# Transposed-column copies, value and router projections split by chunk, and a reordered value product in the attention loop

A Trainium2 kernel in raw Bass, reviewed for correctness before it was run.

## The reference

~~~python
import numpy as np
import jax
import jax.numpy as jnp
def _softmax(x, axis=-1):
    return jax.nn.softmax(x, axis=axis)
def _gelu(x):
    return jax.nn.gelu(x, approximate=True)
def _silu(x):
    return jax.nn.silu(x)
def _sigmoid(x):
    return jax.nn.sigmoid(x)
def _layernorm(x, axis=-1, eps=1e-05):
    m = jnp.mean(x, axis=axis, keepdims=True)
    v = jnp.var(x, axis=axis, keepdims=True)
    return (x - m) / jnp.sqrt(v + eps)
def _scatter_add(tgt, idx, src, axis=0):
    return tgt.at[idx].add(src)
def _segment_sum(src, seg, n):
    return jax.ops.segment_sum(src, seg, n)
kernel_name = 'mk_prb_d1_jaxref_r8_58ccf2'
def setup_inputs(seed: int=0):
    np.random.seed(seed)
    _w = jnp.asarray
    def _L0_attn_setup():
        import jax, jax.numpy as jnp
        import numpy as np
        B, S, D = (2, 256, 256)
        N_HEADS, N_KV_HEADS = (16, 4)
        HEAD_DIM = D // N_HEADS
        def _apply_rope(xh, positions):
            Dh = xh.shape[-1]
            half = Dh // 2
            freqs = 1.0 / 10000.0 ** (jnp.arange(half, dtype=jnp.float32) / half)
            angles = positions[:, None].astype(jnp.float32) * freqs[None, :]
            cos, sin = (jnp.cos(angles), jnp.sin(angles))
            xp = xh.reshape(*xh.shape[:-1], half, 2)
            x0, x1 = (xp[..., 0], xp[..., 1])
            r0 = x0 * cos - x1 * sin
            r1 = x0 * sin + x1 * cos
            return jnp.stack([r0, r1], axis=-1).reshape(xh.shape)
        key = jax.random.key(seed)
        ks = jax.random.split(key, 5)
        x = jax.random.normal(ks[0], (B, S, D), dtype=jnp.float32)
        W_q = jax.random.normal(ks[1], (D, D), dtype=jnp.float32) * 0.02
        W_k = jax.random.normal(ks[2], (D, N_KV_HEADS * HEAD_DIM), dtype=jnp.float32) * 0.02
        W_v = jax.random.normal(ks[3], (D, N_KV_HEADS * HEAD_DIM), dtype=jnp.float32) * 0.02
        W_o = jax.random.normal(ks[4], (D, D), dtype=jnp.float32) * 0.02
        return {'x': x, 'W_q': W_q, 'W_k': W_k, 'W_v': W_v, 'W_o': W_o}
    _L0_attn_in = _L0_attn_setup()
    def _L0_ffn_setup():
        import jax, jax.numpy as jnp
        import numpy as np
        NUM_EXPERTS = 8
        TOP_K = 2
        HIDDEN = 256
        INTER = 256
        SWIGLU_LIMIT = 7.0
        BATCH, SEQ = (4, 256)
        key = jax.random.key(seed)
        k0, k1, k2, k3, k4 = jax.random.split(key, 5)
        x = jax.random.normal(k0, (BATCH, SEQ, HIDDEN), jnp.float32)
        Wr = jax.random.normal(k1, (HIDDEN, NUM_EXPERTS), jnp.float32) * 0.02
        Wg = jax.random.normal(k2, (NUM_EXPERTS, HIDDEN, INTER), jnp.float32) * 0.02
        Wu = jax.random.normal(k3, (NUM_EXPERTS, HIDDEN, INTER), jnp.float32) * 0.02
        Wd = jax.random.normal(k4, (NUM_EXPERTS, INTER, HIDDEN), jnp.float32) * 0.02
        return {'hidden_states': x, 'Wr': Wr, 'Wg': Wg, 'Wu': Wu, 'Wd': Wd}
    _L0_ffn_in = _L0_ffn_setup()
    _d = {'L0_attn_x': _L0_attn_in['x'], 'L0_attn_W_q': _L0_attn_in['W_q'], 'L0_attn_W_k': _L0_attn_in['W_k'], 'L0_attn_W_v': _L0_attn_in['W_v'], 'L0_attn_W_o': _L0_attn_in['W_o'], 'L0_ffn_Wr': _L0_ffn_in['Wr'], 'L0_ffn_Wg': _L0_ffn_in['Wg'], 'L0_ffn_Wu': _L0_ffn_in['Wu'], 'L0_ffn_Wd': _L0_ffn_in['Wd']}
    _x0 = _d['L0_attn_x']
    _d['L0_attn_x'] = jax.random.normal(jax.random.fold_in(jax.random.key(seed), 1), (2, 1024, 256), dtype=_x0.dtype)
    del _x0
    return _d
def reference(L0_attn_x, L0_attn_W_q, L0_attn_W_k, L0_attn_W_v, L0_attn_W_o, L0_ffn_Wr, L0_ffn_Wg, L0_ffn_Wu, L0_ffn_Wd):
    def _L0_attn_ref(x, W_q, W_k, W_v, W_o):
        import jax, jax.numpy as jnp
        import numpy as np
        B, S, D = (2, 256, 256)
        N_HEADS, N_KV_HEADS = (16, 4)
        HEAD_DIM = D // N_HEADS
        def _apply_rope(xh, positions):
            Dh = xh.shape[-1]
            half = Dh // 2
            freqs = 1.0 / 10000.0 ** (jnp.arange(half, dtype=jnp.float32) / half)
            angles = positions[:, None].astype(jnp.float32) * freqs[None, :]
            cos, sin = (jnp.cos(angles), jnp.sin(angles))
            xp = xh.reshape(*xh.shape[:-1], half, 2)
            x0, x1 = (xp[..., 0], xp[..., 1])
            r0 = x0 * cos - x1 * sin
            r1 = x0 * sin + x1 * cos
            return jnp.stack([r0, r1], axis=-1).reshape(xh.shape)
        b, s, d = x.shape
        positions = jnp.arange(s)
        rep = N_HEADS // N_KV_HEADS
        Q = (x @ W_q).reshape(b, s, N_HEADS, HEAD_DIM).transpose(0, 2, 1, 3)
        K = (x @ W_k).reshape(b, s, N_KV_HEADS, HEAD_DIM).transpose(0, 2, 1, 3)
        V = (x @ W_v).reshape(b, s, N_KV_HEADS, HEAD_DIM).transpose(0, 2, 1, 3)
        Qr = _apply_rope(Q, positions)
        K_rep = jnp.tile(K, (1, rep, 1, 1))
        V_rep = jnp.tile(V, (1, rep, 1, 1))
        Kr = _apply_rope(K_rep, positions)
        scores = jnp.einsum('bhqd,bhkd->bhqk', Qr, Kr) / HEAD_DIM ** 0.5
        weights = jax.nn.softmax(scores, axis=-1)
        out = jnp.einsum('bhqk,bhkd->bhqd', weights, V_rep)
        out = out.transpose(0, 2, 1, 3).reshape(b, s, d)
        return out @ W_o
    def _L0_ffn_ref(hidden_states, Wr, Wg, Wu, Wd):
        import jax, jax.numpy as jnp
        import numpy as np
        NUM_EXPERTS = 8
        TOP_K = 2
        HIDDEN = 256
        INTER = 256
        SWIGLU_LIMIT = 7.0
        BATCH, SEQ = (4, 256)
        router_logits = jnp.einsum('bsh,he->bse', hidden_states, Wr)
        topk_logits, selected = jax.lax.top_k(router_logits, TOP_K)
        router_probs = jax.nn.softmax(topk_logits, axis=-1)
        out = jnp.zeros_like(hidden_states)
        for e in range(NUM_EXPERTS):
            w_e = jnp.where(selected == e, router_probs, 0.0).sum(axis=-1, keepdims=True)
            g = jnp.einsum('bsh,hi->bsi', hidden_states, Wg[e])
            g = jnp.clip(jax.nn.silu(g), -SWIGLU_LIMIT, SWIGLU_LIMIT)
            u = jnp.einsum('bsh,hi->bsi', hidden_states, Wu[e])
            h = jnp.einsum('bsi,ih->bsh', g * u, Wd[e])
            out = out + h * w_e
        return out
    x = L0_attn_x
    xn = _layernorm(x, axis=-1)
    x = x + _L0_attn_ref(xn, L0_attn_W_q, L0_attn_W_k, L0_attn_W_v, L0_attn_W_o) + _L0_ffn_ref(xn, L0_ffn_Wr, L0_ffn_Wg, L0_ffn_Wu, L0_ffn_Wd)
    return x
_drawn_inputs = setup_inputs
def setup_inputs(seed=0):
    import zlib
    import numpy as np
    out = dict(_drawn_inputs(seed))
    spreads = {}
    factors = {'L0_attn_W_q': 8.0,
     'L0_attn_W_k': 8.0,
     'L0_attn_W_v': 8.0,
     'L0_attn_W_o': 8.0,
     'L0_ffn_Wr': 5.458,
     'L0_ffn_Wg': 4.736,
     'L0_ffn_Wu': 4.683,
     'L0_ffn_Wd': 4.686}
    for name, (base, spread) in spreads.items():
        noise = np.random.default_rng([zlib.crc32(name.encode()), seed]).standard_normal(out[name].shape)
        drawn = base * np.exp(spread * noise) if base else spread * noise
        out[name] = jnp.asarray(drawn.astype(out[name].dtype))
    for name, factor in factors.items():
        out[name] = (out[name] * factor).astype(out[name].dtype)
    return out
~~~

## The kernel before

This version passed the check below.

Parts that the change does not touch are left out, as marked.

~~~python
import math
from contextlib import ExitStack
import numpy as np
import concourse.bass as bass
from concourse import mybir
F32 = mybir.dt.float32
F32R = mybir.dt.float32r
BF16 = mybir.dt.bfloat16
I32 = mybir.dt.int32
U32 = mybir.dt.uint32
ALU = mybir.AluOpType
ACT = mybir.ActivationFunctionType
X_AXIS = mybir.AxisListType.X
P = 128
HD = 16
LN_EPS = 1e-5
CLAMP = 7.0
FAR = 3.0e38
def build(nc, x, w_q, w_k, w_v, w_o, w_r, w_g, w_u, w_d, cos_t, sin_t, out):
    B, S, D = x.shape
    C = D // P
    NH = w_q.shape[1] // HD
    KV = w_k.shape[1] // HD
    R = NH // KV
    E, _, F = w_g.shape
    NT = B * S // P
    ST_T = S // P
    G = B * KV
    HALF = S // 2
    KT = S // P
    QT = HALF // P
    TB = 4
    STACK = 4 * HD
    QUART = HALF // 2
    NB = 4
    KCOLS = HALF + QUART
    SLOTS = 2 * NT + E - 1
    STEPS = R // 2 * QT
    NI = 4 * STEPS
    NTAKEN = 3 * STEPS
    NV = KV * HD + E
    SW = SLOTS + SLOTS % 2
# ... lines 43 to 46 left out
    q_hl = nc.dram_tensor("q_hl", [B, NH, 2 * HD, S], F32, kind="Internal").ap()
    k_hl = nc.dram_tensor("k_hl", [B, 2, 2, KV * HD, 2 * HALF], F32, kind="Internal").ap()
    xn_d = nc.dram_tensor("xn_d", [NT * P, D], F32, kind="Internal").ap()
    rows_out = nc.dram_tensor("rows_out", [SLOTS * P, D], F32, kind="Internal").ap()
    with ExitStack() as ctx:
        def sb(name, shape, dt=F32):
            return ctx.enter_context(nc.sbuf_tensor(name, shape, dt))
        def sem(name):
            return ctx.enter_context(nc.semaphore(name))
# ... lines 56 to 58 left out
        KC = KV // 2
# ... lines 60 to 156 left out
        bank = [ctx.enter_context(nc.psum_tensor(f"bank{i}", [P, 1024], F32)) for i in range(4)]
# ... lines 158 to 252 left out
        BLOCKS = 2 * B
        PARTS = [(k, m) for b in range(B) for k, m in ((2 * b, 2), (2 * b + 1, 2), (2 * b, 0), (2 * b, 1), (2 * b + 1, 0), (2 * b + 1, 1))]
        NP = len(PARTS)
        VECTOR_COS = (3, 5, 7, 9, 11)
        AHEAD = 2
        PART_SLOTS = (2, 4, 6, 8, 10, 12, 14, 16, 20, 24, 28, 32)
        KEYS_LOAD, FIRST_LOAD, SECOND_LOAD = 11, 12, 16
        LATE_LOADS = {22: (0,), 25: (1,), 28: (2, 3), 30: (4, 5)}
# ... lines 261 to 268 left out
        JOBS = [(0, 0), (0, 1), (0, 2), (2, 2), (2, 0), (2, 1), (1, 0), (1, 1), (3, 0), (3, 1)]
        COPIES = [(0, 0), (0, 1), (0, 2), (1, 2), (2, 0), (2, 1), (2, 2), (3, 2), (1, 0), (1, 1), (3, 0), (3, 1)]
# ... lines 271 to 278 left out
        FIRST_SHARED, SHARED = 16, 21
# ... lines 280 to 296 left out
        def _(sp):
            for k in range(2 * B):
                sp.dma_start(xs[:, k * TB:(k + 1) * TB, :], xt[:, k * TB:(k + 1) * TB, :]).then_inc(x_loaded[k], 16)
            wo_rows = w_o.rearrange("(r c s d) n -> r s d c n", r=R, s=2, d=HD)
            with sp.Fori(0, E) as e:
# ... lines 302 to 334 left out
            def load_ka(g, p):
                for half in range(2):
                    for j in range(2):
                        low, high = 2 * HD * j, STACK + 2 * HD * j
                        sp.dma_start(ka[p][low:low + 2 * HD, half, :].bitcast(F32),
                                     twice(g, j, half, slice(QUART, KCOLS))).then_inc(ka_loaded[p], 16)
                        sp.dma_start(ka[p][high:high + 2 * HD, half, :].bitcast(F32),
                                     twice(g, j, half, slice(0, HALF))).then_inc(ka_loaded[p], 16)
            def load_kb(g, p):
                for half in range(2):
                    for j in range(4):
                        sp.dma_start(kb[p][2 * HD * j:2 * HD * (j + 1), half, :].bitcast(F32),
                                     twice(g, j % 2, half, slice(HALF - P, 2 * HALF - P))).then_inc(kb_loaded[p], 16)
            def load_m(i):
                for n in range(4):
# ... lines 350 to 407 left out
        def _(pool):
# ... lines 409 to 417 left out
            pool.memset(eps[:, :], LN_EPS).then_inc(pool_made, 1)
            pool.memset(wvr[:, :, NV:], 0.0).then_inc(pool_made, 1)
            pool.iota(expert_no[:, :, :], pattern=[[0, 2 * NT], [1, E]], base=0, channel_multiplier=0,
                      allow_small_or_imprecise_dtypes=True).then_inc(pool_made, 1)
            pool.iota(limit[:, :, :], pattern=[[0, E], [P, NT]], base=0, channel_multiplier=0,
                      allow_small_or_imprecise_dtypes=True).then_inc(pool_made, 1)
            pool.iota(slot_no[:, :, :], pattern=[[1, SLOTS], [0, E]], base=0, channel_multiplier=0,
                      allow_small_or_imprecise_dtypes=True).then_inc(pool_made, 1)
            pool.iota(tile_first[:, :, :], pattern=[[0, 2], [P, NT], [0, 2]], base=0, channel_multiplier=0,
                      allow_small_or_imprecise_dtypes=True).then_inc(pool_made, 1)
            pool.iota(row_no[:, :], pattern=[[1, P]], base=0, channel_multiplier=0,
                      allow_small_or_imprecise_dtypes=True).then_inc(pool_made, 1)
            pool.iota(slot_row[:, :], pattern=[[1, SW]], base=0, channel_multiplier=0,
                      allow_small_or_imprecise_dtypes=True).then_inc(pool_made, 1)
            pool.memset(within[:, :, 1:], 1.0).then_inc(pool_made, 1)
            pool.memset(within[:, :, 0:1], 0.0).then_inc(pool_made, 1)
            pool.memset(starts[:, 0:1], 0.0).then_inc(pool_made, 1)
            pool.iota(partition_no[:, :], pattern=[[0, 1]], base=0, channel_multiplier=1,
                      allow_small_or_imprecise_dtypes=True).then_inc(pool_made, 1)
            for p in range(2):
                pool.memset(v_st[p][:, :, HD + 1:], 0.0).then_inc(pool_made, 1)
# ... lines 439 to 473 left out
            for t in range(4, SLOTS):
# ... lines 475 to 478 left out
                if t == 6:
                    times_cos(2)
                if part_at(t - 5) is not None and part_at(t - 5) + AHEAD < NP:
                    q = part_at(t - 5) + AHEAD
                    if q >= 3:
# ... lines 484 to 501 left out
                for k in range(2):
                    pool.tensor_scalar(y_got[k][:, :], y_got[k][:, :], gate[:, k, t:t + 1], None,
                                       ALU.mult).then_inc(mix, 1)
                pool.wait_ge(mix, 4 * t + 2)
                pool.tensor_tensor(y_got[0][:, :], y_got[0][:, :], y_got[1][:, :], ALU.add).then_inc(mix, 1)
                pool.wait_ge(mix, 4 * t + 3)
                pool.tensor_tensor(xs[:, t, :], xs[:, t, :], y_got[0][:, :], ALU.add).then_inc(mix, 1)
                pool.wait_ge(mix, 4 * t + 4)
            MIX_UNITS = 12
            for u in range(2 * G - 1):
                g, h = u // 2, u % 2
                pool.wait_ge(rden_ready, u + 1)
                if g % 2 == 0 and g:
                    pool.wait_ge(attn_ready, g - 1 + h)
                pool.tensor_tensor(side(o_n[h], g % 2), side(o_q, 0),
                                   rden[:, :].unsqueeze(2).to_broadcast([P, HALF // 32, HD]), ALU.mult).then_inc(divided, 1)
                if u < MIX_UNITS:
                    for t in range(u * NT // MIX_UNITS, (u + 1) * NT // MIX_UNITS):
                        mix_tile(t)
                if g % 2 and g < G - 1:
                    pool.wait_ge(attn_ready, g + h)
                    q0 = g // KV * S + h * HALF
                    pool.tensor_copy(attn_t[:, g % KV // 2, q0:q0 + HALF], o_t[h]).then_inc(o_t_free, 1)
                if h and g < G - 2:
                    pool.wait_ge(products_done, 2 * KT * (g + 1))
                    stage_v(g + 2, g % 2)
        @block.scalar
        def _(act):
            def by_chunk(w):
                return w.rearrange("(c p) n -> p c n", p=P)
            act.dma_start(wvr[:, :, 0:KV * HD], by_chunk(w_v)).then_inc(small_loaded, 16)
            act.dma_start(wvr[:, :, KV * HD:NV], by_chunk(w_r)).then_inc(small_loaded, 16)
            act.dma_start(wqk[:, :, 0:NH * HD], by_chunk(w_q)).then_inc(small_loaded, 16)
            act.dma_start(wqk[:, :, NH * HD:], by_chunk(w_k)).then_inc(small_loaded, 16)
            act.dma_start(cos_s[:, :], cos_t).then_inc(small_loaded, 16)
            act.dma_start(sin_s[:, :], sin_t).then_inc(small_loaded, 16)
            def copy_columns(k):
                for c in range(C):
                    act.wait_ge(tr_ready, C * k + c + 1)
                    act.activation(xn_t[k][:, c, :], tr_ps[c], ACT.Copy).then_inc(xn_t_ready, 1)
                act.wait_ge(xn_ready, 2 * (k + 1))
                act.dma_start(xn_d[k * TB * P:(k + 1) * TB * P, :].rearrange("(t p) d -> p t d", p=P),
                              xn[:, k * TB:(k + 1) * TB, :]).then_inc(xn_stored, 16)
            act.wait_ge(pool_made, 7)
            for k in range(2 * B):
                act.wait_ge(stats_ready, k + 1)
                act.activation(std[k % 2][:, :], mean_var[k % 2][:, :, 1], ACT.Sqrt, bias=eps[:, 0:1]).then_inc(std_ready, 1)
                act.wait_ge(shift_ready, k + 1)
                for j in range(TB // 2, TB):
                    last = act.activation(xn[:, k * TB + j, :], xs[:, k * TB + j, :], ACT.Identity,
                                          bias=neg_shift[k % 2][:, j:j + 1], scale=rstd[k % 2][:, j:j + 1])
                last.then_inc(xn_ready, 1)
                if k:
                    copy_columns(k - 1)
            copy_columns(2 * B - 1)
            act.wait_ge(diff_ready, 1)
            act.activation(gate_t[:, 1, :], gate_t[:, 0, :], ACT.Exp).then_inc(gate_exp, 1)
            def copy_projected(k, m):
                act.wait_ge(pj_ready, made(k, 2))
                if m < 2:
                    act.wait_ge(pj_ready, made(k, 1))
                    act.activation(projected(k, m), pj_ps[k, m], ACT.Copy).then_inc(pj_copied, 1)
                else:
                    rows_k = slice(KV * HD * (k % 2), KV * HD * (k % 2 + 1))
                    act.activation(projected(k, m)[0:KV * HD, :], pj_ps[k - k % 2, m][rows_k, :], ACT.Copy).then_inc(pj_copied, 1)
            expert_reg = act.alloc_register("act_expert")
            def take_weights(t):
                act.reg_load(expert_reg, slot_ei[0:1, bass.ds(t, 1)])
                e = act.snap(expert_reg, min_val=0, max_val=E - 1)
                act.activation(w_now[t % 2].rearrange("p c n -> p (c n)"),
                               wgu[:, e, :, :].rearrange("p c n -> p (c n)"), ACT.Copy).then_inc(weights_ready, 1)
            for k, m in COPIES[0:4]:
                copy_projected(k, m)
            act.wait_ge(hot_tile_ready, 1)
            act.activation(in_tile[:, :, 1, :], hot_tile, ACT.Copy, scale=partition_no[:, 0:1]).then_inc(in_tile_ready, 1)
            for k, m in COPIES[4:8]:
                copy_projected(k, m)
            act.wait_ge(experts_known, 1)
            act.wait_ge(experts_loaded, 16 * 3 * C * E)
            take_weights(0)
            def high_part(q):
                n = q % NB
                act.wait_ge(rope_done, q + 1)
                if q >= NB:
                    act.wait_ge(qk_stored[n], stored_before(q))
                act.activation(rope_hi[n][:, :], rope_a[n][:, :], ACT.Copy).then_inc(hi_ready, 1)
            def take_gain(v, k):
                act.wait_ge(mx_scored, scored(v, 4 * k))
                act.activation(gain[k % 2], max_bank(v, 4 * k), ACT.Relu).then_inc(gain_ready, 1)
            def first_gains(steps):
                for n in steps:
                    take_gain(n // STEPS, n % STEPS)
            def expert(t, i, last=False, beside=()):
                if not last:
                    act.wait_ge(xt_ready, t + 2)
                    act.activation(rows_t[1 - i].rearrange("p c n -> p (c n)"), xt_ps[1 - i],
                                   ACT.Copy).then_inc(rows_t_ready, 1)
                act.wait_ge(gu_ready, t + 1)
                act.activation(act_g[i], gu_ps[i][:, 0:F], ACT.Silu).then_inc(silu_ready, 1)
# ... lines 601 to 606 left out
            act.activation(rows_t[0].rearrange("p c n -> p (c n)"), xt_ps[0],
                           ACT.Copy).then_inc(rows_t_ready, 1)
            take_weights(1)
            def store_y(t, i):
                act.wait_ge(y_copied, t + 1)
                act.dma_start(rows_out[bass.ts(t, P), :], y_s[i]).then_inc(y_stored[i], 16)
            for t in range(SLOTS):
# ... lines 614 to 619 left out
                if t >= 3:
                    store_y(t - 3, (t - 3) % 4)
                if part_at(t - 1) is not None and part_at(t - 1) + AHEAD - 1 < NP:
                    high_part(part_at(t - 1) + AHEAD - 1)
            store_y(SLOTS - 3, (SLOTS - 3) % 4)
            def exps(u, first=False, ahead=True):
                for kt in range(KT):
                    s = KT * u + kt
# ... lines 628 to 633 left out
                    if ahead:
                        take_gain(u + 2, kt)
            exps(0, True)
            for u in range(1, 2 * G):
                exps(u, ahead=u < 2 * G - 2)
        @block.vector
        def _(dve):
            dve.sem_inc(o_free, 1)
            for b in range(B):
                for h in range(2):
                    k = 2 * b + h
                    t0 = b * ST_T + h * TB
                    N_LN = 2
                    dve.wait_ge(x_loaded[k], 16)
                    if k >= 2:
                        dve.wait_ge(xn_ready, 2 * (k - 1))
                    for j in range(1 if k >= 2 else 0, TB):
                        last = nc.vector.bn_stats(stats[h][:, j, :], xs[:, t0 + j, :])
                    last.then_inc(dve_ln, 1)
                    dve.wait_ge(dve_ln, N_LN * k + 1)
                    for j in range(TB):
                        last = nc.vector.bn_aggr(mean_var[h][:, j, :], stats[h][:, j, :])
                    last.then_inc(stats_ready, 1)
                    if 1 <= k < 2 * B - 1:
                        dve.wait_ge(x_loaded[k + 1], 16)
                        if k >= 2:
                            dve.wait_ge(xn_ready, 2 * (k - 1))
                        nc.vector.bn_stats(stats[1 - h][:, 0, :], xs[:, t0 + TB, :])
                    dve.wait_ge(std_ready, k + 1)
                    nc.vector.reciprocal(rstd[h][:, :], std[h][:, :]).then_inc(dve_ln, 1)
                    dve.wait_ge(dve_ln, N_LN * k + 2)
                    dve.wait_ge(stats_ready, k + 1)
                    nc.vector.scalar_tensor_tensor(neg_shift[h][:, :], mean_var[h][:, :, 0], -1.0, rstd[h][:, :],
                                                   ALU.mult, ALU.mult).then_inc(shift_ready, 1)
                    for j in range(TB // 2):
                        last = nc.vector.tensor_scalar(xn[:, t0 + j, :], xs[:, t0 + j, :], mean_var[h][:, j, 0:1],
                                                       rstd[h][:, j:j + 1], ALU.subtract, ALU.mult)
                    last.then_inc(xn_ready, 1)
            for b in range(B):
                for h in range(2):
                    k = 2 * b + h
                    t0 = b * ST_T + h * TB
                    dve.wait_ge(vr_ready, k + 1)
                    vr = vr_ps[k].rearrange("p (t n) -> p t n", t=TB)
                    nc.vector.tensor_copy(logits[:, t0:t0 + TB, :], vr[:, :, KV * HD:NV]).then_inc(vr_taken, 1)
                    nc.vector.tensor_copy(v_all[:, t0:t0 + TB, :], vr[:, :, 0:KV * HD]).then_inc(vr_taken, 1)
            n_route = [0]
            def link(ins):
# ... lines 682 to 723 left out
            dve.wait_ge(xn_stored, 16 * 2 * B)
            dve.wait_ge(tr_ready, C * 2 * B)
            def in_pairs(a):
                return a.rearrange("p n (a b) -> p n a b", b=2)
# ... lines 728 to 810 left out
            def join_maxima(v, h):
                dve.wait_ge(mx_taken, taken(v + 1, 0))
                nc.vector.tensor_reduce(neg_mx[:, :], mx[h][:, :, :], X_AXIS, ALU.max, negate=True).then_inc(neg_mx_ready, 1)
            def split_maxima(v, h):
                neg = neg_mx[:, :].rearrange("p (s n) -> p s n", s=2)
# ... lines 816 to 828 left out
            def first_max(n):
# ... lines 830 to 832 left out
                take_low(v, v, k)
                if v and k == 0:
                    turn_maxima(0, 0)
                if k == STEPS - 1:
# ... lines 837 to 877 left out
            def group(g, p, first=False):
                for h in range(2):
                    u = 2 * g + h
                    begun = first and h == 0
                    for k in range(STEPS):
                        if k == 0 and not begun:
                            join_maxima(u + 1, 1 - h)
                        take_a(u + 2, h, k)
                        if k == STEPS - 2 and p == h and not begun:
                            turn_back(g - 1 + h, 1 - h)
                        take_high(u + 2, h, k)
                        if k == 0 and not begun:
                            invert_sums(u - 1)
                            split_maxima(u + 1, 1 - h)
                        take_low(u + 2, h, k)
                        if k == 0:
                            turn_maxima(u + 1, 1 - h)
                    turn_output(u, first and h == 0)
            for g in range(G - 1):
                group(g, g % 2, first=g == 0)
# ... lines 898 to 907 left out
                    nc.vector.tensor_tensor(fin[t % 4], wo_ps[t % 3][:, 0:D], xs[:, t, :], ALU.add).then_inc(fin_ready, 1)
            dve.wait_ge(mix, 4 * NT)
            finish(0)
            turn_output(u)
            invert_sums(u)
            dve.wait_ge(divided, u + 1)
            nc.vector.transpose(attn_t[:, KC - 1, (B - 1) * S:(B - 1) * S + HALF], o_n[0]).then_inc(attn_ready, 1)
            finish(1)
            turn_output(u + 1)
            invert_sums(u + 1)
            dve.wait_ge(rden_ready, u + 2)
            nc.vector.tensor_tensor(side(o_n[1], 1), side(o_q, 0),
                                    rden[:, :].unsqueeze(2).to_broadcast([P, HALF // 32, HD]), ALU.mult).then_inc(divided, 1)
            dve.wait_ge(divided, u + 2)
            nc.vector.transpose(attn_t[:, KC - 1, (B - 1) * S + HALF:B * S], o_n[1]).then_inc(attn_ready, 1)
            finish(2)
        @block.tensor
        def _(pe):
            mm = nc.tensor.matmul
            pe.wait_ge(pool_made, 5)
            for _ in range(24):
                mm(idle_ps, ident[:, :], ident[:, :], start=True, stop=True)
            def columns(k):
                pe.wait_ge(xn_ready, 2 * (k + 1))
                for c in range(C):
                    if k:
                        pe.wait_ge(xn_t_ready, C * (k - 1) + c + 1)
                    for j in range(TB):
                        last = nc.tensor.transpose(tr_ps[c][:, j * P:(j + 1) * P],
                                                   xn[:, k * TB + j, c * P:(c + 1) * P], ident[:, :])
                    last.then_inc(tr_ready, 1)
            columns(0)
            for _ in range(10):
                mm(idle_ps, ident[:, :], ident[:, :], start=True, stop=True)
            pe.wait_ge(small_loaded, 16 * 6)
            pe.wait_ge(pool_made, 8)
            for k in range(2 * B):
                if k < 2 * B - 1:
                    columns(k + 1)
                pe.wait_ge(xn_t_ready, C * (k + 1))
                for j in range(TB):
                    for c in range(C):
                        last = mm(vr_ps[k][:, j * P:(j + 1) * P], xn_t[k][:, c, j * P:(j + 1) * P], wvr[:, c, :],
                                  start=(c == 0), stop=(c == C - 1))
                last.then_inc(vr_ready, 1)
            def project_block(k, m, chunks=range(C)):
                freed = {(2, 0): (0, 0), (2, 1): (0, 1), (3, 0): (3, 2), (3, 1): (2, 1)}.get((k, m))
                if freed is not None and chunks[0] == 0:
                    pe.wait_ge(pj_copied, copied(*freed))
                for c in chunks:
                    if m < 2:
                        last = mm(pj_ps[k, m], wqk[:, c, m * P:(m + 1) * P], xn_t[k][:, c, :],
                                  start=(c == 0), stop=(c == C - 1))
                    else:
                        for i in range(2):
                            last = mm(pj_ps[k, m][KV * HD * i:KV * HD * (i + 1), :], wqk[:, c, m * P:m * P + KV * HD],
                                      xn_t[k + i][:, c, :], start=(c == 0), stop=(c == C - 1), skip_group_check=True)
                if chunks[-1] == C - 1:
                    last.then_inc(pj_ready, 1)
            project_block(*JOBS[0])
            project_block(*JOBS[1])
            pe.wait_ge(vr_taken, 4 * B)
            project_block(*JOBS[2], [0])
            pe.wait_ge(choices_ready, 1)
            hot = onehot[:, :, :, :].rearrange("p k t e -> p e (k t)")
            mm(total_ps.rearrange("p (e n) -> p e n", e=E), ones_b[:, :], hot, start=True, stop=True).then_inc(counts_ready, 1)
            mm(rank_ps.rearrange("p (e n) -> p e n", e=E), earlier[:, :], hot, start=True, stop=True).then_inc(counts_ready, 1)
            project_block(*JOBS[2], [1])
            for k, m in JOBS[3:7]:
                project_block(k, m)
            pe.wait_ge(in_tile_ready, 2)
            for n in range(2 * NT):
                if n % 8 == 0:
                    pe.wait_ge(in_row_ready, n // 8 + 1)
                last = mm(inverse_ps, in_row[:, n, :], in_tile[:, n, :, :].rearrange("p s w -> p (s w)"),
                          start=(n == 0), stop=(n == 2 * NT - 1))
            last.then_inc(inverse_ready, 1)
            for k, m in JOBS[7:9]:
                project_block(k, m)
            project_block(*JOBS[9], [0])
            def score_first(v, q, p, k):
                i, j, rows = 4 * k, k // QT, slice(k % QT * P, (k % QT + 1) * P)
                if v or k:
                    pe.wait_ge(mx_taken, taken(v, 3 * k - 1))
                low, high = max_bank(v, i), max_bank(v, i + 1)
                mm(low.rearrange("p (c n) -> p c n", c=2), qs[q][0:STACK, j, rows], ka[p][0:STACK, :, QUART:HALF],
                   start=True, stop=True).then_inc(mx_scored, 1)
                mm(high.rearrange("p (c n) -> p c n", c=2), qs[q][STACK:P, j, rows], ka[p][STACK:P, :, 0:QUART],
                   start=True, stop=True).then_inc(mx_scored, 1)
            def score_high(v, q, p, k, waited=False):
                i, j, rows = 4 * k + 2, k // QT, slice(k % QT * P, (k % QT + 1) * P)
                if (v or k) and not waited:
                    pe.wait_ge(mx_taken, taken(v, 3 * k))
                mm(max_bank(v, i).rearrange("p (c n) -> p c n", c=2), qs[q][STACK:P, j, rows], ka[p][STACK:P, :, QUART:HALF],
                   start=True, stop=True).then_inc(mx_scored, 1)
            def score_low(v, q, p, k):
                i, j, rows = 4 * k + 3, k // QT, slice(k % QT * P, (k % QT + 1) * P)
                pe.wait_ge(gain_ready, STEPS * v + k + 1)
                mm(max_bank(v, i).rearrange("p (c n) -> p c n", c=2), qs[q][0:STACK, j, rows], ka[p][0:STACK, :, 0:QUART],
                   start=True, stop=True).then_inc(mx_scored, 1)
            def score_second(v, q, p, k, waited=False):
                if (v or k) and not waited:
                    pe.wait_ge(mx_taken, taken(v, 3 * k))
                pe.wait_ge(gain_ready, STEPS * v + k + 1)
                score_high(v, q, p, k, True)
                score_low(v, q, p, k)
            def first_step(n):
                v, k = n // STEPS, n % STEPS
                if k == 0:
                    pe.wait_ge(q_loaded[v], 64)
                i, j, rows = 4 * k, k // QT, slice(k % QT * P, (k % QT + 1) * P)
                for m, (half, keys) in enumerate(((slice(0, STACK), slice(QUART, HALF)), (slice(STACK, P), slice(0, QUART)),
                                                  (slice(STACK, P), slice(QUART, HALF)), (slice(0, STACK), slice(0, QUART)))):
                    if n and m == 0:
                        pe.wait_ge(gain_ready, n)
                    elif n:
                        pe.wait_ge(mx_taken, 3 * (n - 1) + m)
                    mm(max_bank(v, i + m).rearrange("p (c n) -> p c n", c=2), qs[v][half, j, rows], ka[0][half, :, keys],
                       start=True, stop=True).then_inc(mx_scored, 1)
            expert_reg = [pe.alloc_register(f"expert{i}") for i in range(4)]
            def load_expert(t, i):
# ... lines 1029 to 1035 left out
            def gate_up(t, i):
                pe.wait_ge(weights_ready, t + 1)
                pe.wait_ge(rows_t_ready, t + 1)
                for f in range(2 * F // P):
                    for c in range(C):
                        last = mm(gu_ps[i % 2][:, f * P:(f + 1) * P], w_now[i % 2][:, c, f * P:(f + 1) * P], rows_t[i % 2][:, c, :],
                                  start=(c == 0), stop=(c == C - 1))
                last.then_inc(gu_ready, 1)
            def down(t, i, y=None):
                e = expert_of(i)
                if t and y is None:
                    pe.wait_ge(y_copied, t)
                pe.wait_ge(act_ready, t + 1)
                for c in range(C):
                    last = mm(y_ps[i % 2] if y is None else y, act_h[i % 2][:, c * P:(c + 1) * P], wdn[:, e, c, :],
                              start=(c == 0), stop=(c == C - 1))
                last.then_inc(y_ready, 1)
# ... lines 1053 to 1071 left out
            to_columns(0, 0)
            project_block(*JOBS[9], [1])
            for t in range(SLOTS):
                if t == FIRST_SHARED:
                    pe.wait_ge(stacks_padded, 5)
                    pe.wait_ge(pj_copied, len(COPIES))
                    pe.wait_ge(ka_loaded[0], 128)
                expert(t, t % 4, 16 * ((t + 1) // 4 + 1), beside=shared_with(t))
            down(SLOTS - 1, (SLOTS - 1) % 4, last_y_ps)
            def scores(q, v, p, kt, s, j, banks=None, parts=(0, 1)):
                if s is not None and parts[0] == 0:
                    pe.wait_ge(exp_done, 2 * (s - 1) + j + 1)
                out = [st_ps[j][:, i * HALF:(i + 1) * HALF] for i in range(2)]
                half = [slice(STACK * i, STACK * (i + 1)) for i in range(2)]
                first = (0, 2, 3, 1)[kt % QT]
                keys = slice(first * P, (first + 1) * P)
                if kt % QT == 0:
                    for i in parts:
                        mm(out[i], ones_r[half[i], :], ms[v][half[i], j, :], start=True, stop=False)
                for i in parts:
                    if i == 1 and banks is not None:
                        pe.wait_ge(mx_taken, banks)
                    last = mm(out[i], kb[p][half[i], kt // QT, keys], qs[q][half[i], j, :], start=False, stop=True, skip_group_check=kt % QT > 0)
                if parts[-1] == 1:
                    last.then_inc(st_ready, 1)
            def values(p, kt, s, u, columns=slice(0, HALF)):
                if columns.start == 0:
                    pe.wait_ge(exp_done, 2 * (s + 1))
                    if kt == 0:
                        pe.wait_ge(o_free, u + 1)
                for r in range(R):
                    last = mm(o_ps[32 * r:32 * (r + 1), columns], v_st[p][:, key_block(kt), :], probs[kt % 2][:, r, columns],
                              start=(kt == 0 and columns.start == 0), stop=(kt == KT - 1), skip_group_check=True)
                if columns.stop == HALF:
                    last.then_inc(products_done, 1)
            def values_between(q, kv, p, kt, s, u, score):
                values(p, kt, s, u, slice(0, P))
                scores(q, kv, p, kt + 1, s + 1, 1, None, (0,))
                score_high(*score)
                score_low(*score)
                scores(q, kv, p, kt + 1, s + 1, 1, None, (1,))
                values(p, kt, s, u, slice(P, HALF))
            def values_behind(q, kv, p, s, u, score):
                scores(q, kv, p, 1, s + 1, 1, None, (0,))
                score_high(*score)
                score_low(*score)
                scores(q, kv, p, 1, s + 1, 1, None, (1,))
                if u % 2 == 0:
                    pe.wait_ge(v_staged, u // 2 + 1)
                values(p, 0, s, u)
            pe.wait_ge(kb_loaded[0], 128)
            pe.wait_ge(m_loaded[0], 64)
            pe.wait_ge(mx_taken, taken(2, 0))
            scores(0, 0, 0, 0, None, 0)
            pe.wait_ge(y_copied, SLOTS)
            scores(0, 0, 0, 0, None, 1)
            def project_tile(t, chunks):
                for c in chunks:
                    if c == 0:
                        if t >= 3:
                            pe.wait_ge(fin_ready, t - 2)
                        if t == 0:
                            pe.wait_ge(wo_loaded, 16 * 2 * R)
                            pe.wait_ge(o_t_free, 2 + 2 * (G - 2) // 2)
                            pe.wait_ge(mx_taken, taken(2 * G, 0))
                    if c == KC - 1 and t == KT:
                        pe.wait_ge(attn_ready, G - 1)
                    if c == KC - 1 and t == KT + QT:
                        pe.wait_ge(attn_ready, G)
                    last = mm(wo_ps[t % 3][:, 0:D], attn_t[:, c, t * P:(t + 1) * P], wo_s[:, c, :],
                              start=(c == 0), stop=(c == KC - 1))
                if chunks[-1] == KC - 1:
                    last.then_inc(wo_ready, 1)
            def project(n, kt):
                jobs = [(t, c) for t in out_tiles(n) for c in range(KC)]
                for t, c in jobs[len(jobs) * kt // KT:len(jobs) * (kt + 1) // KT]:
                    project_tile(t, [c])
            def group(g, p, last):
                for h in range(2):
                    u = 2 * g + h
                    ahead = 2 * (1 - p) + h
                    for kt in range(KT):
                        s = KT * u + kt
                        if not last:
# ... lines 1156 to 1159 left out
                            score_first(u + 2, ahead, 1 - p, kt)
                        if kt == KT - 1 and h == 0:
                            pe.wait_ge(m_loaded[1], 64 * (g + 1))
                        if kt == KT - 1 and h == 1 and not last:
                            pe.wait_ge(kb_loaded[1 - p], 128 * ((g - p) // 2 + p) + 128)
                            pe.wait_ge(m_loaded[0], 64 * (g + 2))
                        if kt % QT < QT - 1 and not last:
                            scores(2 * p + h, h, p, kt + 1, s + 1, 0)
                            if kt == 0:
# ... lines 1169 to 1172 left out
                        for j in range(2):
                            free = taken(u + 2, 3 * kt) if j == 1 and not last else None
                            if kt < KT - 1:
                                scores(2 * p + h, h, p, kt + 1, s + 1, j, free)
# ... lines 1177 to 1180 left out
                        if not last:
                            score_second(u + 2, ahead, 1 - p, kt, True)
                        if last:
                            project(h, kt)
                        if h == 0 and kt == 0:
                            pe.wait_ge(v_staged, g + 1)
                        values(p, kt, s, u)
            for g in range(G):
                group(g, g % 2, g == G - 1)
# ... lines 1190 to 1203 left out
NAMES = ["L0_attn_x", "L0_attn_W_q", "L0_attn_W_k", "L0_attn_W_v", "L0_attn_W_o",
         "L0_ffn_Wr", "L0_ffn_Wg", "L0_ffn_Wu", "L0_ffn_Wd"]
def kernel(**inputs):
# ... lines 1207 to 1212 left out
    args = [nc.dram_tensor(n, a.shape, F32, kind="ExternalInput").ap() for n, a in arrays.items()]
    out = nc.dram_tensor("out", arrays["in_L0_attn_x"].shape, F32, kind="ExternalOutput").ap()
# ... lines 1215 to 1218 left out
~~~

## The change

The layer-norm phase is pipelined more finely. The scalar engine copies the first transposed chunk of the previous block between its square root and its wait for the shift. The tensor engine runs that chunk's value and router products before transposing the next block, then adds the second chunk, with one opening matmul per PSUM bank. In the attention loop, the first slice of the value product moves behind the high score product, so that the tensor engine feeds the other engines sooner.

~~~diff
--- before.py
+++ after.py
@@ -534,27 +534,32 @@
             act.dma_start(wqk[:, :, 0:NH * HD], by_chunk(w_q)).then_inc(small_loaded, 16)
             act.dma_start(wqk[:, :, NH * HD:], by_chunk(w_k)).then_inc(small_loaded, 16)
             act.dma_start(cos_s[:, :], cos_t).then_inc(small_loaded, 16)
             act.dma_start(sin_s[:, :], sin_t).then_inc(small_loaded, 16)
-            def copy_columns(k):
-                for c in range(C):
-                    act.wait_ge(tr_ready, C * k + c + 1)
-                    act.activation(xn_t[k][:, c, :], tr_ps[c], ACT.Copy).then_inc(xn_t_ready, 1)
+            def copy_columns(k, c):
+                act.wait_ge(tr_ready, C * k + c + 1)
+                act.activation(xn_t[k][:, c, :], tr_ps[c], ACT.Copy).then_inc(xn_t_ready, 1)
+            def store_normed(k):
                 act.wait_ge(xn_ready, 2 * (k + 1))
                 act.dma_start(xn_d[k * TB * P:(k + 1) * TB * P, :].rearrange("(t p) d -> p t d", p=P),
                               xn[:, k * TB:(k + 1) * TB, :]).then_inc(xn_stored, 16)
             act.wait_ge(pool_made, 7)
             for k in range(2 * B):
                 act.wait_ge(stats_ready, k + 1)
                 act.activation(std[k % 2][:, :], mean_var[k % 2][:, :, 1], ACT.Sqrt, bias=eps[:, 0:1]).then_inc(std_ready, 1)
+                if k:
+                    copy_columns(k - 1, 0)
                 act.wait_ge(shift_ready, k + 1)
                 for j in range(TB // 2, TB):
                     last = act.activation(xn[:, k * TB + j, :], xs[:, k * TB + j, :], ACT.Identity,
                                           bias=neg_shift[k % 2][:, j:j + 1], scale=rstd[k % 2][:, j:j + 1])
                 last.then_inc(xn_ready, 1)
                 if k:
-                    copy_columns(k - 1)
-            copy_columns(2 * B - 1)
+                    copy_columns(k - 1, 1)
+                    store_normed(k - 1)
+            for c in range(C):
+                copy_columns(2 * B - 1, c)
+            store_normed(2 * B - 1)
             act.wait_ge(diff_ready, 1)
             act.activation(gate_t[:, 1, :], gate_t[:, 0, :], ACT.Exp).then_inc(gate_exp, 1)
             def copy_projected(k, m):
                 act.wait_ge(pj_ready, made(k, 2))
@@ -940,17 +945,20 @@
             for _ in range(10):
                 mm(idle_ps, ident[:, :], ident[:, :], start=True, stop=True)
             pe.wait_ge(small_loaded, 16 * 6)
             pe.wait_ge(pool_made, 8)
+            def values_logits(k, c):
+                pe.wait_ge(xn_t_ready, C * k + c + 1)
+                for j in range(TB):
+                    last = mm(vr_ps[k][:, j * P:(j + 1) * P], xn_t[k][:, c, j * P:(j + 1) * P], wvr[:, c, :],
+                              start=(c == 0 and j == 0), stop=(c == C - 1), skip_group_check=True)
+                if c == C - 1:
+                    last.then_inc(vr_ready, 1)
             for k in range(2 * B):
+                values_logits(k, 0)
                 if k < 2 * B - 1:
                     columns(k + 1)
-                pe.wait_ge(xn_t_ready, C * (k + 1))
-                for j in range(TB):
-                    for c in range(C):
-                        last = mm(vr_ps[k][:, j * P:(j + 1) * P], xn_t[k][:, c, j * P:(j + 1) * P], wvr[:, c, :],
-                                  start=(c == 0), stop=(c == C - 1))
-                last.then_inc(vr_ready, 1)
+                values_logits(k, 1)
             def project_block(k, m, chunks=range(C)):
                 freed = {(2, 0): (0, 0), (2, 1): (0, 1), (3, 0): (3, 2), (3, 1): (2, 1)}.get((k, m))
                 if freed is not None and chunks[0] == 0:
                     pe.wait_ge(pj_copied, copied(*freed))
@@ -1104,11 +1112,11 @@
                               start=(kt == 0 and columns.start == 0), stop=(kt == KT - 1), skip_group_check=True)
                 if columns.stop == HALF:
                     last.then_inc(products_done, 1)
             def values_between(q, kv, p, kt, s, u, score):
-                values(p, kt, s, u, slice(0, P))
                 scores(q, kv, p, kt + 1, s + 1, 1, None, (0,))
                 score_high(*score)
+                values(p, kt, s, u, slice(0, P))
                 score_low(*score)
                 scores(q, kv, p, kt + 1, s + 1, 1, None, (1,))
                 values(p, kt, s, u, slice(P, HALF))
             def values_behind(q, kv, p, s, u, score):
~~~

## The check

The check is the build for the chip, then a run in the instruction-level simulator with its race detector on. The run must end, and the outputs must be finite and agree with the reference within bounds. The ways it can end:

A. it passes
B. a data race: two accesses to the same memory (SBUF, PSUM or DRAM) that nothing orders, a PSUM bank conflict among them
C. a semaphore race: a wait that different increments can meet, or an increment or clear that is not ordered with a wait and can change what the wait sees
D. deadlock or hang: instructions wait on each other for ever, whether the build finds the cycle, the simulator stops, or the run times out
E. NaN or inf turns up in an output or on the way
F. wrong values: finite, but they differ from the reference by more than the check allows
G. a read of memory that was never written or still holds another tile's data, or an access out of bounds
H. the build refuses the kernel: no space, an operand or instruction that the hardware rules do not allow, or a check of the builder such as low-precision accumulation
I. the chip stops the program with an error

## The review, before the run

**Sizes.** B=2, S=1024 and D=256 give C=2, TB=4, four layer-norm blocks, QT=4 and KT=8. The hard-coded chunks 0 and 1 cover C.

**PSUM accumulation in `vr_ps[k]` (the riskiest edit).** The old loop finished both chunks of one j before the next j, each with its own start. The new loop runs c=0 for all four j, then the transposes of `columns(k + 1)`, then c=1. A start per j would clear the bits of the earlier columns, and their c=1 products would then overwrite.

The code uses `start=(c == 0 and j == 0)`. Four slices of 128 fp32 make 2 KiB, one whole bank, and each output has 128 rows, so all four quadrants are written. The Trainium skill, "PSUM — Partial Sum Buffer", says a first matmul clears the written-bits of the whole bank on the quadrants it touches. So j=1..3 at c=0 find clear bits and overwrite, and c=1 finds set bits and adds. `skip_group_check=True` is on every matmul, as in `values`. The interleaved transposes go to `tr_ps`. `tr_ps` cannot share a bank with `vr_ps[0..2]`, because the passing version already kept those results live while `tr_ps` was in use.

**Bank of `vr_ps[3]`.** `values_logits(3, 0)` now starts at `xn_t_ready` 7, while the scalar engine may still be reading `tr_ps[1]`. The old code waited for 8. This fails only if `vr_ps[3]` shares a bank with `tr_ps[1]`. The bank layout is not shown. Two `tr_ps` banks and four `vr_ps` banks fit in eight without sharing. This is the place that deserves the least trust.

**Semaphores, block by block.**
- ACT at k=1 waits `tr_ready` 1 after its Sqrt. `columns(0)` supplies it and needs only `xn_ready` 2 and the identity.
- PE `values_logits(0, 0)` waits `xn_t_ready` 1, which comes from that copy. `columns(1)` waits `xn_ready` 4 (ACT normalises block 1 after the copy), then `xn_t_ready` 1 and 2.
- ACT at k=2 waits `tr_ready` 3, from `columns(1)` chunk 0, which is already free to run.
- PE then waits 3, 4, 5, 6, 7 and 8 on `xn_t_ready`. ACT emits the copies in exactly that order, (0,0), (0,1) through (3,1). No cycle appears.
- The vector layer-norm loop waits on `x_loaded`, `stats_ready`, `std_ready`, `xn_ready` and its own counter. None is raised by PE.

**Buffers.**
- `tr_ps[c]` is rewritten only after `pe.wait_ge(xn_t_ready, C * (k - 1) + c + 1)`: safe.
- In the layer-norm phase each `xn_t[k][:, c, :]` has one writer, and `C * k + c + 1` covers just the chunk read: safe.
- `vr_ready` still comes from the last matmul of each block, after `columns(k + 1)`, so later users see the same order.
- `std[k % 2]` is rewritten after ACT has passed the shift wait of block k-2: unchanged.
- `store_normed` keeps its `xn_ready` wait. Four stores of 16 still make `16 * 2 * B`.
- `xn_ready` has two incrementing engines, but the vector half of block k+1 needs `std_ready` k+2. ACT issues that Sqrt after its own half of block k, as before.
- `project_block(0, 0)` still follows a wait for `xn_t_ready` 8, so reuse of the transpose banks remains ordered.

**`values_between`.** The moved slice 0 raises no semaphore; only `columns.stop == HALF` increments `products_done`. No engine can wait on it, so placing it behind the `mx_taken` wait of `score_high` cannot close a cycle. The leading `scores(..., (0,))` waits `exp_done` at 2s+2, the same value the slice waits for. `values_behind` carries the kt=0 staging wait, so the sliced form should serve later kt, where start is False. Both slices still precede `products_done`, so reuse of `probs` is unchanged. The order of `mx_scored` increments is unchanged.

**Numerics.** Each output still adds c=0 then c=1. No dtype or index changes.

Chances: A 0.91, B 0.03, C 0.01, D 0.01, E 0.01, F 0.015, G 0.005, H 0.01, I 0.
Forecast: A

## The result

The version passed the check. It also gave the right result on a Trainium2 chip.

## An earlier try

An earlier version of this change gave wrong values:

~~~text
output 0 (2, 1024, 256): relative error 6.115e-01 (under 2e-2 is asked for); farthest at (1, 613, 171): -2.9820690155029297 for -19.174007415771484
~~~

From that version to this one:

~~~diff
--- before.py
+++ after.py
@@ -944,19 +944,19 @@
             columns(0)
             for _ in range(10):
                 mm(idle_ps, ident[:, :], ident[:, :], start=True, stop=True)
             pe.wait_ge(small_loaded, 16 * 6)
             pe.wait_ge(pool_made, 8)
             def values_logits(k, c):
                 pe.wait_ge(xn_t_ready, C * k + c + 1)
                 for j in range(TB):
                     last = mm(vr_ps[k][:, j * P:(j + 1) * P], xn_t[k][:, c, j * P:(j + 1) * P], wvr[:, c, :],
-                              start=(c == 0), stop=(c == C - 1), skip_group_check=True)
+                              start=(c == 0 and j == 0), stop=(c == C - 1), skip_group_check=True)
                 if c == C - 1:
                     last.then_inc(vr_ready, 1)
             for k in range(2 * B):
                 values_logits(k, 0)
                 if k < 2 * B - 1:
                     columns(k + 1)
                 values_logits(k, 1)
             def project_block(k, m, chunks=range(C)):
                 freed = {(2, 0): (0, 0), (2, 1): (0, 1), (3, 0): (3, 2), (3, 1): (2, 1)}.get((k, m))
~~~

## Which parts matter

Each of these was run through the same check:

- the change without its part at lines 549 to 549 (from `act.wait_ge(shift_ready, k + 1)`) of the kernel before: read memory that it had not written, or went out of bounds ("RuntimeError: Attempt to read data for sbuf tensor xn_t0 (id: 9) accessed memory that's uninitialized")
- the change without its part at lines 944 to 952 (from `for k in range(2 * B):`) of the kernel before: passed the check

## Why

**Written-bits in `vr_ps[k]`.** The tensor engine now runs chunk 0 for all four tiles j, then `columns(k + 1)`, then chunk 1. The four 128-column slices form one 512-column fp32 bank.

The Trainium skill, "PSUM — Partial Sum Buffer", says a matmul that opens a group clears the written-bits of the whole bank on the quadrants it writes, and leaves the data. A matmul without the flag overwrites where the bit is clear and adds where it is set. With `start=(c == 0 and j == 0)` only the first matmul clears. Tiles 1 to 3 of chunk 0 find clear bits and overwrite, and all four tiles of chunk 1 find set bits and add.

The earlier try shows the slip. Its `start=(c == 0)` opened a group at each j, so the start of j=3 left only the bits of j=3 set. In chunk 1, tiles 0, 1 and 2 overwrote their chunk-0 products, so values and router logits there came from channels 128 to 255 alone. That run failed with a relative error of 6.115e-01, and only that flag changed before the passing version. The farthest row fits: row 613 of batch 1 is tile 4, so block 3 with j=0, a damaged tile.

The old loop could start at each j, because each tile was complete before the next start and clearing bits keeps data.

**Counts of `xn_t_ready`.** `pe.wait_ge(xn_t_ready, C * k + c + 1)` only counts copies. It means the right chunk because the scalar engine copies (0,0), (0,1), (1,0) and so on, in that order.

The run without the insertion before `act.wait_ge(shift_ready, k + 1)` confirms this. The copy of (0,0) was then missing and (0,1) raised the count to 1. `values_logits(0, 0)` was released and read an unwritten `xn_t0`, which is the reported error.

**No cycle.** At k, the scalar engine copies chunk 0 of block k-1 before normalising block k. Its `tr_ready` wait needs only `columns(k - 1)`, which rests on block k-1 being normalised, on earlier copies and on the loads and constants that the tensor engine awaits before the loop. Calling `copy_columns(k, 0)` there instead would make the engine wait for transposes that need its own later `xn_ready` increment, so it would hang (not run).

**Reuse of `tr_ps`.** `columns` rewrites a chunk only after `pe.wait_ge(xn_t_ready, C * (k - 1) + c + 1)`, which follows its copy. `values_logits(3, 0)` may start while `tr_ps[1]` is still being read. The bank layout is not printed, but a shared bank would have put an unordered write beside that read, and the race detector reported none.

**Tensor-engine loop.** With the old loop put back at lines 944 to 952, the version also passed. The scalar-engine split therefore passes the check with either loop.

**`values_between`.** The first slice of `values` moved behind `score_high`. It raises no semaphore, since only `columns.stop == HALF` increments `products_done`, so no waiter lost an earlier increment. The preceding `scores` call, with s+1 and j=1, waits for `exp_done` at 2s+2, the value that `values` itself waits for.

**Not settled.** No run isolates the `values_between` reorder, and its callers are left out. What each part gains in time is not shown.

## On a chip

This version gave the right result on a Trainium2 chip, so little is left open beyond other timings and inputs. The written-bit rule it relies on is measured on trn2 in the Trainium skill's PSUM page, which also says that one group clearing another's bits raises no error on the chip, so only a comparison with a reference would show that slip.

## The review in hindsight

The forecast of a pass was right. The deciding step was "A start per j would clear the bits of the earlier columns, and their c=1 products would then overwrite." That is how the earlier try failed, and the review then showed from the bank size and the quadrants that a single opening matmul avoids it.

The copy order was the other step that counted. The review listed the scalar engine's copies as "(0,0), (0,1) through (3,1)" and matched them to the waits one by one. The run without the early copy of chunk 0 shows that a count stands for the right chunk only while every copy of that list is made.

The point left open, whether `vr_ps[3]` shares a bank with `tr_ps[1]`, rested on counting banks that fit, because the layout is not printed. The review said so and marked it as the least trusted place, and the pass closes it. The runs show no flaw in these steps.

## What to carry to other kernels

When a loop over slices of one PSUM bank is interchanged with the loop over the contraction, recheck every start flag. A start clears the written-bits of the whole bank on its quadrants, so it may come only when no other slice there holds an unfinished sum. When a wait on a counting semaphore is made finer, list the producer's increments in order and check that each count still stands for the piece that is read.
